# A change to a kernel

A Trainium2 kernel in raw Bass. Each change is traced through the code before it is run; then its result is given, and at the end why.

## The inputs

From the reference program:

~~~python
kernel_name = 'mk_recurrent_d1_jaxref_r8_dc89c3'
~~~

The reference program's inputs, by name, type and shape:

~~~text
L0_attn_x: float32 [8, 512, 128]
L0_attn_Wqkv: float32 [128, 384]
L0_attn_bqkv: float32 [384]
L0_attn_Wg: float32 [128, 341]
L0_attn_bg: float32 [341]
L0_attn_Wu: float32 [128, 341]
L0_attn_bu: float32 [341]
L0_attn_Wd: float32 [341, 128]
L0_attn_bd: float32 [128]
L0_attn_g1: float32 [128]
L0_attn_b1: float32 [128]
L0_attn_g2: float32 [128]
L0_attn_b2: float32 [128]
L0_ffn_cn_w1: float32 [128, 128]
L0_ffn_cn_b1: float32 [128]
L0_ffn_cn_w2: float32 [128, 64]
L0_ffn_cn_b2: float32 [64]
L0_ffn_cn_w3: float32 [64, 32]
L0_ffn_cn_b3: float32 [32]
L0_ffn_cn_w4: float32 [32, 1]
L0_ffn_cn_b4: float32 [1]
L0_ffn_gc_w1: float32 [128, 64]
L0_ffn_gc_b1: float32 [64]
L0_ffn_gc_w2: float32 [64, 32]
L0_ffn_gc_b2: float32 [32]
L0_ffn_gc_w3: float32 [32, 1]
L0_ffn_gc_b3: float32 [1]
L0_ffn_adaptive_range: float32 [1]
~~~

## The kernel

This version passes the check below. Parts that the changes do not touch are left out, as marked.

~~~python
from contextlib import ExitStack
import concourse.bass as bass
from concourse import mybir
F32 = mybir.dt.float32
F32R = mybir.dt.float32r
BF16 = mybir.dt.bfloat16
ALU = mybir.AluOpType
ACT = mybir.ActivationFunctionType
P = 128
BATCHES, SEQ, D = 8, 512, 128
TILES = SEQ // P
NTILE = BATCHES * TILES
HID = 2 * 512 // 3
CHUNKS = -(-HID // P)
CHUNK_ROWS = [min(P, HID - c * P) for c in range(CHUNKS)]
ACT_NORMS = 5
DOWN_ROWS = CHUNK_ROWS[:-1] + [CHUNK_ROWS[-1] + 2]
EARLY = 2
X1_SLOTS = {0: 5, 8: 6, 9: 7}
PAIRS = BATCHES // 2
CYCLES = 3
HALVES = ((0, 1), (2, 3))
NORM_AFTER = ((0, 1), (1, 2))
SLOTS = CYCLES * PAIRS
LN_EPS, ATTN_EPS = 1e-5, 1e-6
BASE_COUPLING, W_GLOBAL, W_TOKEN = 0.1, 0.7, 0.3
BLK = D // 4
OFFSET = 0.25
WARM = 8
COLS = ["bq", "bk", "bv", "bd", "cn_b1", "cn_b2", "cn_b3", "cn_b4", "range", "gc_b1", "gc_b2", "gc_b3", "g1", "b1"] + \
    [f"bg{c}" for c in range(CHUNKS)] + [f"bu{c}" for c in range(CHUNKS)]
COL = {name: i for i, name in enumerate(COLS)}
SMALL = {"cn_w2": 64, "cn_w3": 64, "cn_w4": 4, "gc_w1": 64, "gc_w2": 32, "gc_w3": P, "eye": P}
SMALL_AT = {n: sum(list(SMALL.values())[:i]) for i, n in enumerate(SMALL)}
EYE = SMALL_AT["eye"]
def gated_block(nc, x, w_first, w_small, w_ffn, w_down, cols, rows, out):
    x_dram = x.rearrange("b (p t) d -> b p (t d)", t=TILES)
    out_dram = out.rearrange("b (p t) d -> b p (t d)", t=TILES)
    with ExitStack() as ctx:
        def sb(name, shape, dt=F32):
            return ctx.enter_context(nc.sbuf_tensor(name, shape, dt))
        def sem(name):
            return ctx.enter_context(nc.semaphore(name))
# ... lines 44 to 61 left out
        def sm(name, rows_=P):
            return small[0:rows_, SMALL_AT[name]:SMALL_AT[name] + SMALL[name]]
# ... lines 64 to 66 left out
        tx_tok = sb("tx_tok", [P, BATCHES, TILES, D])
        pq = sb("pq", [P, NTILE, 2, D])
        r_tok = sb("r_tok", [P, NTILE, D])
        r_flat = r_tok[:, :, :].rearrange("p n d -> p (n d)")
        first_raw = r_flat[:, 0:640]
# ... lines 72 to 74 left out
        x1g = sb("x1g", [P, BATCHES, TILES, D])
        x1_hi, x1_lo = sb("x1_hi", [P, BATCHES, SEQ], F32R), sb("x1_lo", [P, BATCHES, SEQ], F32R)
        xT_hi, xT_lo = sb("xT_hi", [P, 2, SEQ], F32R), sb("xT_lo", [P, 2, SEQ], F32R)
        q_stage = sb("q_stage", [P, 2, 2, SEQ])
        eq, qf = q_stage[:, 0], q_stage[:, 1]
        h1 = q_stage
# ... lines 81 to 83 left out
        u1, x1n = sb("u1", [P, 2, TILES, D]), sb("x1n", [P, 2, TILES, D])
        h2, h3 = sb("h2", [P, 2, SEQ]), sb("h3", [P, 2, SEQ // 2])
        pq_flat = pq[:, :, :, :].rearrange("p n a d -> p (n a d)")
        def in_pq(at, n):
            return pq_flat[:, at * SEQ:(at + n) * SEQ]
        hid = [in_pq(3 * i, 3).rearrange("p (c n) -> p c n", c=CHUNKS) for i in range(2)]
        sg = [in_pq(6 + i, 1) for i in range(2)]
# ... lines 91 to 100 left out
        rden = sb("rden", [P, BATCHES, TILES])
        sums, ctx_sum = sb("sums", [P, 2, BATCHES]), sb("ctx_sum", [P, BATCHES])
        sum_hi, sum_lo = sums[:, 0], sums[:, 1]
        half_sums = sb("half_sums", [P, 2, 2])
        gh1, gh2, gt = sb("gh1", [P, BATCHES]), sb("gh2", [P, BATCHES]), sb("gt", [P, BATCHES])
# ... lines 106 to 109 left out
        bank = [ctx.enter_context(nc.psum_tensor(f"bank{i}", [P, SEQ], F32)) for i in range(6)]
        bank67 = ctx.enter_context(nc.psum_tensor("bank67", [P, TILES, SEQ // 2], F32))
# ... lines 112 to 114 left out
        ps_h1, ps_h2 = [bank[3], bank[4]], [bank[1], bank[2]]
        ps_h3 = bank[5][:, 0:SEQ // 2]
        ps_warm = bank67[:, 0, 0:D]
        ps_w, ps_wq = bank[1], bank[5][:, 0:D]
# ... lines 119 to 136 left out
        ffn_hi_ready, pool_const, cols_ready, consts_ready = sem("ffn_hi_ready"), sem("pool_const"), sem("cols_ready"), sem("consts_ready")
        warm_ready, nm0_ready, xT0_ps, xT0_hi_ready, sums_ready, std0_ready = [
            sem(n) for n in ("warm_ready", "nm0_ready", "xT0_ps", "xT0_hi_ready", "sums_ready", "std0_ready")]
        centre_ready, shifted_ready, diag_ready, w_ps, rstd0_ready = [
            sem(n) for n in ("centre_ready", "shifted_ready", "diag_ready", "w_ps", "rstd0_ready")]
# ... lines 142 to 146 left out
        xn_ready, tx_ready = sem("xn_ready"), sem("tx_ready")
        xT_ps, xT_hi_ready, xT_lo_ready = sem("xT_ps"), sem("xT_hi_ready"), sem("xT_lo_ready")
        q_ps, eq_ready, qf_ready = sem("q_ps"), sem("eq_ready"), sem("qf_ready")
        k_ps, ek_ready, kf_ready, v_ready, pq_ready = [sem(n) for n in ("k_ps", "ek_ready", "kf_ready", "v_ready", "pq_ready")]
        kv_ps, kv_ready, num_ps, u1_ready = sem("kv_ps"), sem("kv_ready"), sem("num_ps"), sem("u1_ready")
        den_ready, rden_ready, x1n_ready, x1T_ps, x1_hi_ready, x1_lo_ready, x1g_ready = [
            sem(n) for n in ("den_ready", "rden_ready", "x1n_ready", "x1T_ps", "x1_hi_ready", "x1_lo_ready", "x1g_ready")]
        ctx_ready, gf_ps, gf_act, base_ready = sem("ctx_ready"), sem("gf_ps"), sem("gf_act"), sem("base_ready")
        h1_ps, h1_ready, h2_ps, h2_ready = sem("h1_ps"), sem("h1_ready"), sem("h2_ps"), sem("h2_ready")
        h3_ps, h3_ready, z_ps, tt_ready = sem("h3_ps"), sem("h3_ready"), sem("z_ps"), sem("tt_ready")
# ... lines 157 to 164 left out
        def gate_of(n):
            return bank[1] if n == 2 else ps_gate[n % 2]
        def up_of(n):
            return bank[2] if n == 2 else ps_up[n % 2]
# ... lines 169 to 175 left out
            sp.dma_start(small[:, 0:EYE], w_small[:, 0:EYE]).then_inc(small_loaded, 16)
            sp.dma_start(row[:], rows.to_broadcast([P, row.shape[1]])).then_inc(rows_loaded, 16)
            sp.dma_start(ffn_raw[:], w_ffn).then_inc(ffn_loaded, 16)
            sp.dma_start(wd[:], w_down).then_inc(down_loaded, 16)
            for b in range(3, BATCHES):
                sp.dma_start(x_tok[:, b], x_dram[b]).then_inc(x_loaded[b], 16)
            for b in range(BATCHES):
                if b == 0:
                    sp.wait_ge(xn0_ready, TILES)
                else:
                    sp.wait_ge(xn_ready, b)
                for to, frm in ((0, 2 * BLK), (2 * BLK, 0)):
                    sp.dma_start(tx_tok[:, b, :, to:to + 2 * BLK],
                                 xn_tok[:, b, :, frm:frm + 2 * BLK]).then_inc(blocks_moved[b], 16)
            for b in range(BATCHES - 2):
                sp.wait_ge(y_ready, b + 1)
                sp.dma_start(out_dram[b], yb[b % 2]).then_inc(y_stored[b % 2], 16)
            def store_last(half):
                b = BATCHES - 1
                tiles = HALVES[half]
                sp.wait_ge(y_last, half + 1)
                sp.dma_start(out_dram[b][:, tiles[0] * D:(tiles[-1] + 1) * D],
                             u2[b % 2][:, tiles[0]:tiles[-1] + 1].rearrange("p t d -> p (t d)")).then_inc(y_stored[b % 2], 16)
            store_last(0)
            store_last(1)
            sp.wait_ge(y_stored[0], 16 * (BATCHES // 2))
            sp.wait_ge(y_stored[1], 16 * (BATCHES // 2 + 1))
        @block.gpsimd
        def _(pool):
            steps = [0]
            def link(ins):
                steps[0] += 1
                ins.then_inc(pool_step, 1)
                pool.wait_ge(pool_step, steps[0])
            def power(i, b):
                pool.wait_ge(mv_ready[i], b + 1)
                pool.tensor_scalar(nm[i][:, b], mv[i][:, b, :, 0], -1.0, 0.0, ALU.mult, ALU.add)
                link(pool.tensor_scalar(ve[i][:, b], mv[i][:, b, :, 1], 1.0, LN_EPS, ALU.mult, ALU.add))
                return pool.tensor_tensor(rstd[i][:, b], ve[i][:, b], minus_half[:], ALU.pow)
            def norm_x(b):
                link(power(0, b))
                for t in range(TILES):
                    last = pool.tensor_scalar(xn_tok[:, b, t], x_tok[:, b, t], nm[0][:, b, t:t + 1],
                                              rstd[0][:, b, t:t + 1], ALU.add, ALU.mult)
                last.then_inc(xn_ready, 1)
            def rstd_of(i, b):
                link(power(i, b))
                pool.tensor_tensor(nmr[i][:, b], nm[i][:, b], rstd[i][:, b], ALU.mult).then_inc(rstd_ready[i], 1)
            def multiply_rows(b, tiles, wanted):
                pool.wait_ge(un_ready, wanted)
                ts = slice(tiles[0], tiles[-1] + 1)
                return pool.tensor_tensor(yb[b % 2][:, ts], un[b % 2][:, ts], tx_tok[:, b, ts], ALU.mult)
            def add_rows_to(b, tiles):
                ts = slice(tiles[0], tiles[-1] + 1)
                return pool.tensor_tensor(yb[b % 2][:, ts], yb[b % 2][:, ts], x_tok[:, b, ts], ALU.add)
            def norm_x1(b):
                pool.wait_ge(rstd_ready[1], b + 1)
                pool.wait_ge(x1n_ready, b)
                pool.wait_ge(x1T_ps, b - 1)
                pool.wait_ge(x1g_ready, b - 1)
                for t in range(TILES):
                    last = pool.tensor_scalar(x1n[:, b % 2, t], u1[:, b % 2, t], nm[1][:, b, t:t + 1],
                                              rstd[1][:, b, t:t + 1], ALU.add, ALU.mult)
                last.then_inc(x1n_ready, 1)
            def scale_x1(b):
                pool.wait_ge(x1n_ready, b + 1)
                if b == 0:
                    pool.wait_ge(rows_loaded, 16)
                pool.tensor_tensor(x1g[:, b], x1n[:, b % 2], row_g1.unsqueeze(1).to_broadcast([P, TILES, D]),
                                   ALU.mult).then_inc(x1g_ready, 1)
            def negate_twisted(b):
                pool.wait_ge(blocks_moved[b], 32)
                middle = tx_tok[:, b, :, BLK:3 * BLK]
                pool.tensor_scalar(middle, middle, -1.0, 0.0, ALU.mult, ALU.add).then_inc(tx_ready, 1)
            def scalars_2(j):
                pool.wait_ge(cpl_ready, PAIRS + j + 1)
                c0, c1 = [cpl[:, j + PAIRS * n].rearrange("p a t -> p (a t)") for n in range(2)]
                a1, b1, t0 = [ab[:, j, i] for i in (0, 1, 4)]
                link(pool.tensor_tensor(t0, c0, c1, ALU.mult))
                pool.tensor_scalar(a1, t0, -1.0, 1.0, ALU.mult, ALU.add)
                link(pool.tensor_tensor(b1, c0, c1, ALU.add))
            def scalars_3(j):
                pool.wait_ge(cpl_ready, 2 * PAIRS + j + 1)
                c2 = cpl[:, j + 2 * PAIRS].rearrange("p a t -> p (a t)")
                a1, b1, a, b, t0, t1 = [ab[:, j, i] for i in range(6)]
                pool.tensor_tensor(t1, c2, b1, ALU.mult)
                link(pool.tensor_tensor(t0, c2, a1, ALU.mult))
                pool.tensor_tensor(a, a1, t1, ALU.subtract)
                pool.tensor_tensor(b, b1, t0, ALU.add).then_inc(ab_ready, 1)
            def gate_rows(b):
                pool.wait_ge(g_ready, b + 1)
                pool.tensor_tensor(tx_tok[:, b], xn_tok[:, b], row_g2.unsqueeze(1).to_broadcast([P, TILES, D]),
                                   ALU.mult)
                link(pool.tensor_tensor(xn_tok[:, b], xn_tok[:, b],
                                        row_b2.unsqueeze(1).to_broadcast([P, TILES, D]), ALU.mult))
                pool.tensor_tensor(x_tok[:, b], x_tok[:, b], xn_tok[:, b], ALU.add).then_inc(mn_ready, 1)
            pool.memset(minus_half[:], -0.5).then_inc(pool_const, 1)
            pool.wait_ge(pool_const, 1)
            pool.wait_ge(cols_loaded, 16)
            pool.tensor_scalar(bias_col[:], col[:, 0:2], 1.0, 1.0, ALU.mult, ALU.add).then_inc(shifted_ready, 1)
            norm_x(1)
            for b in range(BATCHES + 2):
                if b + 2 < BATCHES:
                    norm_x(b + 2)
                if b >= 2:
                    rstd_of(1, b - 2)
                if b - 2 >= ACT_NORMS:
                    norm_x1(b - 2)
                if 3 <= b < BATCHES + 1:
                    scale_x1(b - 3)
                for done in {6: (0, 1, 2), 7: (3, 4, 5), 8: (6,), 9: (7,)}.get(b, ()):
                    negate_twisted(done)
            for j in range(PAIRS):
                scalars_2(j)
            pool.wait_ge(r_ready, 2 * (PAIRS + 2))
            for i in range(2):
                pool.memset(hid[i][64:P, CHUNKS - 1], 1.0).then_inc(hid_ones, 1)
            pool.wait_ge(hid_ones, 2)
            for j in range(PAIRS):
                scalars_3(j)
                if j < 2:
                    scale_x1(BATCHES - 2 + j)
            gate_rows(0)
            gate_rows(1)
            for b in range(1, BATCHES - 1):
                gate_rows(b + 1)
                rstd_of(2, b - 1)
            b = BATCHES - 3
            pool.wait_ge(y_ready, b)
            pool.wait_ge(mn_ready, BATCHES)
            pool.wait_ge(y_stored[b % 2], 16 * (b // 2))
            link(multiply_rows(b, range(TILES), b + 1))
            add_rows_to(b, range(TILES)).then_inc(y_ready, 1)
            b = BATCHES - 2
            pool.wait_ge(mv_ready[2], b + 2)
            link(pool.tensor_scalar(nm[2][:, b], mv[2][:, b, :, 0], -1.0, 0.0, ALU.mult, ALU.add))
            pool.wait_ge(late_ready, 1)
            pool.tensor_tensor(nmr[2][:, b], nm[2][:, b], rstd[2][:, b], ALU.mult).then_inc(rstd_ready[2], 1)
            pool.wait_ge(y_stored[b % 2], 16 * (b // 2))
            multiply_rows(b, (0,), b + 1)
            link(multiply_rows(b, (1,), b + 2))
            add_rows_to(b, HALVES[0]).then_inc(y6_half, 1)
            link(multiply_rows(b, HALVES[1], b + 3))
            add_rows_to(b, HALVES[1]).then_inc(y_ready, 1)
        @block.scalar
        def _(act):
            def hi_x(b):
                act.wait_ge(xT_ps, b)
                if b >= 2:
                    act.wait_ge(k_ps, TILES * (b - 1))
                act.activation(xT_hi[:, b % 2], ps_xT[:], ACT.Identity, bias=offset[:, 0:1],
                               accum_out=sum_hi[:, b:b + 1]).then_inc(xT_hi_ready, 1)
            def hi_first(half):
                act.wait_ge(xT0_ps, half + 1)
                act.activation(xT_hi[:, 0, 2 * P * half:2 * P * (half + 1)], ps_xT0[half], ACT.Identity,
                               bias=offset[:, 0:1], accum_out=half_sums[:, half, 0:1]).then_inc(xT0_hi_ready, 1)
            def exp_q(b):
                act.wait_ge(q_ps, b + 1)
                if b >= 2:
                    act.wait_ge(qf_ready, b - 1)
                act.activation(eq[:, b % 2], ps_q[:], ACT.Exp, bias=minus_one[:, 0:1]).then_inc(eq_ready, 1)
            def token_tile(n):
                act.wait_ge(k_ps, n + 1)
                if n >= 3:
                    act.wait_ge(kf_ready, n - 2)
                act.activation(ek[:, n % 3], ps_k[n % 3][:, 0:D], ACT.Exp, bias=minus_one[:, 0:1]).then_inc(ek_ready, 1)
                if n >= 3:
                    act.wait_ge(kv_ps, n - 2)
                act.copy(v1[:, n % 3, 0:D], ps_k[n % 3][:, D:2 * D]).then_inc(v_ready, 1)
                act.copy(pq[:, n].rearrange("p a d -> p (a d)"), ps_k[n % 3][:, 2 * D:4 * D]).then_inc(pq_ready, 1)
            def norm_1(b, tiles=range(TILES)):
                act.wait_ge(rstd_ready[1], b + 1)
                if b >= 2:
                    act.wait_ge(x1T_ps, b - 1)
                    act.wait_ge(x1g_ready, b - 1)
                for t in tiles:
                    last = act.activation(x1n[:, b % 2, t], u1[:, b % 2, t], ACT.Identity,
                                          scale=rstd[1][:, b, t:t + 1], bias=nmr[1][:, b, t:t + 1])
                if tiles[-1] == TILES - 1:
                    last.then_inc(x1n_ready, 1)
            def hi_x1(b):
                act.wait_ge(x1T_ps, b + 1)
                act.copy(x1_hi[:, b], ps_x1T[b // 7]).then_inc(x1_hi_ready, 1)
            def global_act(i):
                act.wait_ge(gf_ps, i + 1)
                if i == 2:
                    act.activation(gt[:], ps_gf[:, 2], ACT.Tanh, scale=0.5, bias=half_gb3[:, 0:1]).then_inc(gf_act, 1)
                else:
                    m, dst, name = ((64, gh1, "gc_b1"), (32, gh2, "gc_b2"))[i]
                    act.activation(dst[0:m], ps_gf[0:m, i], ACT.Gelu, scale=1.0 / SEQ if i == 0 else 1.0,
                                   bias=col[0:m, COL[name]:COL[name] + 1]).then_inc(gf_act, 1)
            def gelu_1(s, pars=(0, 1)):
                for par in pars:
                    m = 2 * s + par
                    act.wait_ge(h1_ps, m + 1)
                    if s >= 2:
                        act.wait_ge(h2_ps, s - 1)
                    act.activation(h1[:, s % 2, par], ps_h1[par][:], ACT.Gelu,
                                   scale=-1.0 if s >= 2 * PAIRS else 1.0, bias=col[:, COL["cn_b1"]:COL["cn_b1"] + 1]).then_inc(h1_ready, 1)
            def gelu_2(s):
                act.wait_ge(h2_ps, s + 1)
                if s >= 2:
                    act.wait_ge(h3_ps, s - 1)
                for ch in range(2):
                    cs = slice(ch * 256, (ch + 1) * 256)
                    act.activation(h2[:, s % 2, cs], ps_h2[s % 2][:, cs], ACT.Gelu,
                                   bias=col[:, COL["cn_b2"]:COL["cn_b2"] + 1]).then_inc(h2_ready, 1)
            def gelu_3(s):
                act.wait_ge(h3_ps, s + 1)
                if s >= 2:
                    act.wait_ge(z_ps, s - 1)
                act.activation(h3[:, s % 2], ps_h3, ACT.Gelu,
                               bias=col[:, COL["cn_b3"]:COL["cn_b3"] + 1]).then_inc(h3_ready, 1)
            def tanh_z(s):
                act.wait_ge(z_ps, s + 1)
                act.activation(tt[:, s].rearrange("p par (ch u) -> p u ch par", ch=2),
                               ps_z[:, s].rearrange("p (u ch par) -> p u ch par", u=2, ch=2), ACT.Tanh,
                               bias=half_b4[:, 0:1], scale=0.5).then_inc(tt_ready, 1)
            def coupling(s):
                j = s % PAIRS
                act.wait_ge(tt_ready, s + 1)
                if s == 0:
                    act.wait_ge(base_ready, 1)
                for par in range(2):
                    last = act.activation(cpl[:, s, par], tt[:, s, par], ACT.Identity, scale=gain[:, 1:2],
                                          bias=base[:, 2 * j + par:2 * j + par + 1])
                last.then_inc(cpl_ready, 1)
            def scale_xn(b):
                act.wait_ge(ab_ready, b // 2 + 1)
                if b == EARLY:
                    act.wait_ge(tt_ready, SLOTS)
                else:
                    act.wait_ge(o_ready, b)
                for t in range(TILES):
                    i = TILES * (b % 2) + t
                    last = act.mul(ps_ax[:, t], xn_tok[:, b, t], ab[:, b // 2, 2, i:i + 1])
                last.then_inc(ax_ready, 1)
            def silu_o(b):
                act.wait_ge(o_ready, b + 1)
                act.activation(xn_tok[:, b], xn_tok[:, b], ACT.Silu).then_inc(g_ready, 1)
            def silu_gate(n):
                b, c = divmod(n, CHUNKS)
                act.wait_ge(gate_ps, n + 1)
                if n >= 2:
                    act.wait_ge(hid_ready, n - 1)
                if n == 0:
                    act.wait_ge(bffn_ready, 1)
                m = CHUNK_ROWS[c]
                act.activation(sg[n % 2][0:m], gate_of(n)[0:m], ACT.Silu,
                               bias=bffn[0:m, c:c + 1]).then_inc(sg_ready, 1)
            def norm_2(b, tiles=range(TILES)):
                act.wait_ge(rstd_ready[2], b + 1)
                if 1 <= b < BATCHES - 3:
                    act.wait_ge(y_ready, b)
                for t in tiles:
                    last = act.activation(un[b % 2][:, t] if b >= BATCHES - 3 else ps_un[:, t], u2[b % 2][:, t],
                                          ACT.Identity, scale=rstd[2][:, b, t:t + 1], bias=nmr[2][:, b, t:t + 1])
                    if t == TILES - 1 or (b == BATCHES - 2 and t < 2):
                        last.then_inc(un_ready, 1)
            def root(b, tiles, half):
                act.wait_ge(mv_ready[2], b + half + 2)
                ts = slice(tiles[0], tiles[-1] + 1)
                act.activation(std[:, b % 2, ts], mv[2][:, b, ts, 1], ACT.Sqrt, bias=eps[:, 0:1]).then_inc(root_ready, 1)
# ... lines 439 to 530 left out
        def _(dve):
            steps = [0]
            def mark(ins):
                steps[0] += 1
                ins.then_inc(dve_step, 1)
                return ins
            def link(ins):
                mark(ins)
                dve.wait_ge(dve_step, steps[0])
            def measure(i, b, src, tiles=range(TILES)):
                for t in tiles:
                    last = dve.bn_stats(st[i][:, b, t], src[:, t])
                last.then_inc(st_ready[i], 1)
            def measure_part(b, tiles):
                for t in tiles:
                    last = dve.bn_stats(st[0][:, b, t], x_tok[:, b, t])
                return last
            def moments(i, b, tiles=range(TILES), half=0):
                dve.wait_ge(st_ready[i], b + half + 1)
                for t in tiles:
                    last = dve.bn_aggr(mv[i][:, b, t], st[i][:, b, t])
                last.then_inc(mv_ready[i], 1)
            def stats(i, b, src):
                measure(i, b, src)
                moments(i, b)
            def stats_x(b):
                dve.wait_ge(x_loaded[b], 16)
                stats(0, b, x_tok[:, b])
            def norm_first(b):
                dve.wait_ge(std0_ready, 1)
                dve.reciprocal(rstd[0][:, b], std0[:]).then_inc(rstd0_ready, 1)
                dve.wait_ge(rstd0_ready, 1)
                dve.wait_ge(nm0_ready, 1)
                for t in range(TILES):
                    dve.tensor_scalar(xn_tok[:, b, t], x_tok[:, b, t], nm[0][:, b, t:t + 1],
                                      rstd[0][:, b, t:t + 1], ALU.add, ALU.mult).then_inc(xn0_ready, 1)
            def lo_first(half):
                dve.wait_ge(xT0_hi_ready, half + 1)
                cs = slice(2 * P * half, 2 * P * (half + 1))
                ins = dve.scalar_tensor_tensor(out=xT_lo[:, 0, cs], in0=ps_xT0[half], scalar=offset[:, 0:1],
                                               in1=xT_hi[:, 0, cs].bitcast(F32), op0=ALU.add, op1=ALU.subtract,
                                               accum_out=half_sums[:, half, 1:2])
                if half:
                    ins.then_inc(xT_lo_ready, 1)
            def lo_x(b):
                dve.wait_ge(xT_hi_ready, b)
                if b >= 2:
                    dve.wait_ge(k_ps, TILES * (b - 1))
                dve.scalar_tensor_tensor(out=xT_lo[:, b % 2], in0=ps_xT[:], scalar=offset[:, 0:1],
                                         in1=xT_hi[:, b % 2].bitcast(F32), op0=ALU.add, op1=ALU.subtract,
                                         accum_out=sum_lo[:, b:b + 1]).then_inc(xT_lo_ready, 1)
            def feature_q(b):
                dve.wait_ge(eq_ready, b + 1)
                if b >= 2:
                    dve.wait_ge(num_ps, b - 1)
                dve.scalar_tensor_tensor(out=qf[:, b % 2], in0=eq[:, b % 2], scalar=1.0, in1=ps_q[:],
                                         op0=ALU.min, op1=ALU.max).then_inc(qf_ready, 1)
            def feature_k(n):
                dve.wait_ge(pq_ready, n + 1)
                if n >= 3:
                    dve.wait_ge(kv_ps, n - 2)
                dve.scalar_tensor_tensor(out=kf[:, n % 3], in0=ek[:, n % 3], scalar=1.0, in1=ps_k[n % 3][:, 0:D],
                                         op0=ALU.min, op1=ALU.max).then_inc(kf_ready, 1)
            def copy_kv(b):
                dve.wait_ge(kv_ps, TILES * (b + 1))
                if b >= 2:
                    dve.wait_ge(num_ps, b - 1)
                dve.tensor_copy(kv_sb[:, b % 2], ps_kv[:, 0:D + 1]).then_inc(kv_ready, 1)
            def add_eps(b):
                dve.wait_ge(num_ps, b + 1)
                dve.tensor_scalar(den[:, b], ps_num[:, :, D], ATTN_EPS, None, ALU.add).then_inc(den_ready, 1)
            def invert_den(b):
                dve.wait_ge(den_ready, b + 1)
                dve.reciprocal(rden[:, b], den[:, b]).then_inc(rden_ready, 1)
            def attend(b):
                dve.wait_ge(rden_ready, b + 1)
                if b >= 2:
                    dve.wait_ge(x1n_ready, b - 1)
                for t in range(TILES):
                    last = dve.scalar_tensor_tensor(out=u1[:, b % 2, t], in0=ps_num[:, t, 0:D],
                                                    scalar=rden[:, b, t:t + 1], in1=xn_tok[:, b, t],
                                                    op0=ALU.mult, op1=ALU.add)
                last.then_inc(u1_ready, 1)
            def measure_u1(b):
                dve.wait_ge(u1_ready, b + 1)
                measure(1, b, u1[:, b % 2])
            def stats_u1(b):
                measure_u1(b)
                moments(1, b)
            def lo_x1(b):
                dve.wait_ge(x1_hi_ready, b + 1)
                dve.tensor_tensor(x1_lo[:, b], ps_x1T[b // 7], x1_hi[:, b].bitcast(F32), ALU.subtract).then_inc(x1_lo_ready, 1)
            def coupling(s):
                j = s % PAIRS
                dve.wait_ge(tt_ready, s + 1)
                dve.scalar_tensor_tensor(out=cpl[:, s], in0=tt[:, s], scalar=gain[:, 1:2],
                                         in1=base[:, 2 * j:2 * j + 2].unsqueeze(2).to_broadcast([P, 2, TILES]),
                                         op0=ALU.mult, op1=ALU.add).then_inc(cpl_ready, 1)
            def next_r(s):
                cycle, j = divmod(s, PAIRS)
                dve.wait_ge(cpl_ready, s + 1)
                for i in range(2 * TILES):
                    if cycle == 1 and i % TILES == 0:
                        dve.wait_ge(s_ready, 2 * j + i // TILES + 1)
                    n = 2 * TILES * j + i
                    c = cpl[:, s, i // TILES, i % TILES:i % TILES + 1]
                    if cycle == 0:
                        ins = dve.scalar_tensor_tensor(out=r_tok[:, n], in0=pq[:, n, 1], scalar=c, in1=pq[:, n, 0],
                                                       op0=ALU.mult, op1=ALU.add)
                    else:
                        ins = dve.scalar_tensor_tensor(out=r_tok[:, n], in0=pq[:, n, 1], scalar=c, in1=r_tok[:, n],
                                                       op0=ALU.mult, op1=ALU.subtract)
                    if i % TILES == TILES - 1:
                        ins.then_inc(r_ready, 1)
            def minus_s(b):
                j, par = divmod(b, 2)
                dve.wait_ge(r_ready, b + 1)
                for t in range(TILES):
                    n = TILES * b + t
                    last = dve.scalar_tensor_tensor(out=pq[:, n, 1], in0=pq[:, n, 0], scalar=cpl[:, j, par, t:t + 1],
                                                    in1=pq[:, n, 1], op0=ALU.mult, op1=ALU.subtract)
                last.then_inc(s_ready, 1)
# ... lines 653 to 666 left out
            def o3(b):
                j = b // 2
                dve.wait_ge(ax_ready, b - EARLY + 1)
                for t in range(TILES):
                    i = TILES * (b % 2) + t
                    last = dve.scalar_tensor_tensor(out=xn_tok[:, b, t], in0=tx_tok[:, b, t],
                                                    scalar=ab[:, j, 3, i:i + 1], in1=ps_ax[:, t],
                                                    op0=ALU.mult, op1=ALU.add)
                last.then_inc(o_ready, 1)
# ... lines 676 to 687 left out
            def residual_2(b):
                dve.wait_ge(down_ps, b + 1)
                dve.wait_ge(x1g_ready, b + 1)
                if b >= 2:
                    dve.wait_ge(un_ready, b - 1)
                dve.tensor_tensor(u2[b % 2], ps_down[b % 2][:].rearrange("p (t d) -> p t d", t=TILES), x1g[:, b],
                                  ALU.add).then_inc(u2_ready, 1)
                dve.wait_ge(u2_ready, b + 1)
                stats(2, b, u2[b % 2])
# ... lines 697 to 710 left out
            def rstd_6():
                dve.wait_ge(root_ready, 1)
                dve.reciprocal(rstd[2][:, BATCHES - 2], std[:, 0]).then_inc(late_ready, 1)
            def rstd_last(half):
                b = BATCHES - 1
                tiles = HALVES[half]
                ts = slice(tiles[0], tiles[-1] + 1)
                dve.wait_ge(root_ready, 2 + half)
                dve.reciprocal(rstd[2][:, b, ts], std[:, b % 2, ts]).then_inc(late_ready, 1)
            def residual_last(half):
                b = BATCHES - 1
                dve.wait_ge(down_ps, BATCHES + half + 1)
                if half == 0:
                    dve.wait_ge(x1g_ready, BATCHES)
                for t in HALVES[half]:
                    last = dve.tensor_tensor(ps_last[t][:, 0:D], ps_last[t][:, 0:D], x1g[:, b, t], ALU.add)
                last.then_inc(u2_ready, 1)
            def measure_last(half):
                dve.wait_ge(u2_ready, BATCHES + half + 1)
                for t in HALVES[half]:
                    last = dve.bn_stats(st[2][:, BATCHES - 1, t], ps_last[t][:, 0:D])
                last.then_inc(st_ready[2], 1)
            def finish(b):
                dve.wait_ge(un_ready, b + 1)
                dve.wait_ge(mn_ready, b + 1)
                if b >= 2:
                    dve.wait_ge(y_stored[b % 2], 16 * (b // 2))
                link(dve.tensor_tensor(ps_un, ps_un, tx_tok[:, b], ALU.mult))
                dve.tensor_tensor(yb[b % 2], ps_un, x_tok[:, b], ALU.add).then_inc(y_ready, 1)
            def centre_last(t):
                b = BATCHES - 1
                dve.wait_ge(mv_ready[2], BATCHES + t // 2 + 1)
                if t == 0:
                    dve.wait_ge(mn_ready, BATCHES)
                dve.scalar_tensor_tensor(out=ps_last[t][:, 0:D], in0=ps_last[t][:, 0:D],
                                         scalar=mv[2][:, b, t, 0:1], in1=tx_tok[:, b, t],
                                         op0=ALU.subtract, op1=ALU.mult).then_inc(centred, 1)
            def finish_last(t):
                b = BATCHES - 1
                dve.wait_ge(centred, t + 1)
                dve.wait_ge(late_ready, 2 + t // 2)
                last = dve.scalar_tensor_tensor(out=u2[b % 2][:, t], in0=ps_last[t][:, 0:D],
                                                scalar=rstd[2][:, b, t:t + 1], in1=x_tok[:, b, t],
                                                op0=ALU.mult, op1=ALU.add)
                if t % 2:
                    last.then_inc(y_last, 1)
            def bias_rows():
                dve.wait_ge(mix_zero, 1)
                for i, name in enumerate(("bd", "b1")):
                    last = dve.tensor_copy(mix[:, CHUNK_ROWS[-1] + i:CHUNK_ROWS[-1] + i + 1],
                                           col[:, COL[name]:COL[name] + 1])
                last.then_inc(mix_ready, 1)
            def small_columns():
                bias_rows()
                dve.tensor_scalar(half_b4[:], col[:, COL["cn_b4"]:COL["cn_b4"] + 1], 0.5, None, ALU.mult)
                dve.tensor_scalar(half_gb3[:], col[:, COL["gc_b3"]:COL["gc_b3"] + 1], 0.5, None, ALU.mult)
                dve.tensor_scalar(gain[:, 0:1], col[:, COL["range"]:COL["range"] + 1], W_GLOBAL, None, ALU.mult)
                dve.tensor_scalar(gain[:, 1:2], col[:, COL["range"]:COL["range"] + 1], W_TOKEN, None,
                                  ALU.mult).then_inc(cols_ready, 1)
            def add_rows():
                dve.wait_ge(mix_ps, 1)
                dve.wait_ge(down_loaded, 16)
                dve.tensor_tensor(wd[:, CHUNKS - 1], wd[:, CHUNKS - 1], ps_wd, ALU.add).then_inc(wd_ready, 1)
            dve.memset(spread, 1.0 / (D * OFFSET)).then_inc(warm_ready, 1)
            dve.memset(minus_one[:], -1.0)
            dve.memset(v1[:, :, D:D + 1], 1.0)
            dve.memset(mix, 0.0).then_inc(mix_zero, 1)
            dve.memset(eps[:], LN_EPS)
            dve.memset(offset[:], OFFSET)
            dve.memset(minus_mean[:], -1.0 / D)
            dve.memset(bias_diag[:, 2 * D:3 * D], 0.0)
            for i, s in enumerate((-1.0, 1.0, 1.0, -1.0)):
                dve.memset(minus_mean_sign[BLK * i:BLK * (i + 1)], -s / D)
                last = dve.memset(sign[BLK * i:BLK * (i + 1)], s)
            last.then_inc(consts_ready, 1)
            dve.wait_ge(consts_ready, 1)
            stats_x(0)
            dve.wait_ge(mv_ready[0], 1)
            dve.tensor_scalar(nm[0][:, 0], mv[0][:, 0, :, 0], -1.0, None, ALU.mult).then_inc(nm0_ready, 1)
            norm_first(0)
            dve.wait_ge(x_loaded[1], 16)
            measure(0, 1, x_tok[:, 1])
            moments(0, 1)
            dve.wait_ge(first_hi_ready, 1)
            dve.tensor_tensor(first_lo[:, 4 * D:5 * D], ps_wq, first_hi[:, 4 * D:5 * D].bitcast(F32),
                              ALU.subtract).then_inc(first_ready, 1)
            lo_first(0)
            lo_first(1)
            dve.wait_ge(first_hi_ready, 2)
            dve.tensor_tensor(first_lo[:, 0:4 * D], ps_w[:], first_hi[:, 0:4 * D].bitcast(F32),
                              ALU.subtract).then_inc(first_ready, 1)
            dve.wait_ge(x_loaded[2], 16)
            measure_part(2, (0, 1, 2))
            for b in range(BATCHES):
                if b >= 2:
                    add_eps(b - 2)
                feature_q(b)
                if b >= 2:
                    invert_den(b - 2)
                feature_k(TILES * b)
                if b == 0:
                    measure_part(2, (3,)).then_inc(st_ready[0], 1)
                    moments(0, 2)
                if b >= 1:
                    copy_kv(b - 1)
                if b >= 2:
                    attend(b - 2)
                feature_k(TILES * b + 1)
                if b == BATCHES - 1:
                    dve.wait_ge(sums_ready, 1)
                    dve.wait_ge(xT_lo_ready, BATCHES)
                    dve.scalar_tensor_tensor(out=ctx_sum[:], in0=sum_hi, scalar=-OFFSET * SEQ, in1=sum_lo,
                                             op0=ALU.add, op1=ALU.add).then_inc(ctx_ready, 1)
                if b == 0:
                    small_columns()
                if 1 <= b < BATCHES - 1:
                    lo_x(b + 1)
                if b >= 2:
                    measure_u1(b - 2)
                feature_k(TILES * b + 2)
                if b == 0:
                    lo_x(1)
                if b >= 2:
                    moments(1, b - 2)
                feature_k(TILES * b + 3)
                if b + 3 < BATCHES:
                    dve.wait_ge(x_loaded[b + 3], 16)
                    measure(0, b + 3, x_tok[:, b + 3])
                if 3 <= b < BATCHES - 1:
                    lo_x1(b - 3)
                if b + 3 < BATCHES:
                    moments(0, b + 3)
                if b == 0:
                    dve.wait_ge(xT_lo_ready, 1)
                    dve.tensor_tensor(sums[:, :, 0], half_sums[:, 0], half_sums[:, 1], ALU.add).then_inc(sums_ready, 1)
                    add_rows()
                if b == 1:
                    dve.wait_ge(ffn_hi_ready, 1)
                    dve.scalar_tensor_tensor(out=ffn_lo[:], in0=ffn_raw[:], scalar=col[:, COL["g1"]:COL["g1"] + 1],
                                             in1=ffn_hi[:].bitcast(F32), op0=ALU.mult,
                                             op1=ALU.subtract).then_inc(ffn_ready, 1)
            add_eps(BATCHES - 2)
            invert_den(BATCHES - 2)
            attend(BATCHES - 2)
            copy_kv(BATCHES - 1)
            lo_x1(BATCHES - 4)
            stats_u1(BATCHES - 2)
            add_eps(BATCHES - 1)
            invert_den(BATCHES - 1)
            attend(BATCHES - 1)
            for c, m in enumerate(CHUNK_ROWS):
                last = dve.tensor_tensor(bffn[0:m, c::CHUNKS], ps_bf[0:m, c::CHUNKS],
                                         col[0:m, COL["bg0"] + c::CHUNKS], ALU.add)
            last.then_inc(bffn_ready, 1)
            stats_u1(BATCHES - 1)
            lo_x1(BATCHES - 3)
            dve.wait_ge(gf_act, 3)
            dve.tensor_scalar(base[:], gt[:], gain[:, 0:1], BASE_COUPLING, ALU.mult, ALU.add).then_inc(base_ready, 1)
            for s in range(SLOTS):
                if s < 2 * PAIRS:
                    next_r(s)
                else:
                    coupling(s)
                if s < BATCHES - 1:
                    minus_s(s)
                if s == BATCHES - 2:
                    minus_s(BATCHES - 1)
                if s in (BATCHES - 1, BATCHES):
# ... lines 879 to 912 left out
            rstd_last(1)
            centre_last(3)
            finish_last(2)
            finish_last(3)
        @block.tensor
        def _(pe):
            def transposes(dst, src):
                for t in range(TILES):
                    last = pe.transpose(dst[:, t * P:(t + 1) * P], src[:, t], eye)
                return last
            def centre_weights():
                pe.wait_ge(centre_ready, 2)
                pe.wait_ge(first_loaded, 16)
                pe.matmul(ps_wq, centre, first_raw[:, 4 * D:5 * D], start=True, stop=False)
                pe.matmul(ps_w[:, 3 * D:4 * D], centre_sign, first_raw[:, 3 * D:4 * D], start=True, stop=True)
                pe.matmul(ps_w[:, 0:3 * D], centre, first_raw[:, 0:3 * D], start=True, stop=False)
                pe.wait_ge(diag_ready, 1)
                pe.matmul(ps_wq, spread, bias_diag[:, 3 * D:4 * D], start=False, stop=True).then_inc(w_ps, 1)
                pe.matmul(ps_w[:, 0:3 * D], spread, bias_diag[:, 0:3 * D], start=False, stop=True).then_inc(w_ps, 1)
            def warm_up(count):
                for _ in range(count):
                    pe.matmul(ps_warm, spread, spread, start=True, stop=True)
            def transpose_first():
                for t in range(TILES):
                    pe.wait_ge(xn0_ready, t + 1)
                    last = pe.transpose(ps_xT0[t // 2][:, t % 2 * P:(t % 2 + 1) * P], xn_tok[:, 0, t], eye)
                    if t in (1, 3):
                        last.then_inc(xT0_ps, 1)
            def transpose_x(b):
                pe.wait_ge(xn_ready, b)
                if b >= 1:
                    pe.wait_ge(xT_lo_ready, b)
                if b >= 5:
                    pe.wait_ge(x1_lo_ready, b - 4)
                transposes(ps_xT, xn_tok[:, b]).then_inc(xT_ps, 1)
            def project_q(b):
                if b == 0:
                    pe.wait_ge(xT0_hi_ready, 2)
                    pe.wait_ge(first_ready, 1)
                else:
                    pe.wait_ge(xT_hi_ready, b)
                if b >= 1:
                    pe.wait_ge(qf_ready, b)
                hi, lo = xT_hi[:, b % 2], xT_lo[:, b % 2]
                wq = slice(4 * D, 5 * D)
                pe.matmul(ps_q[:], first_hi[:, wq], hi, start=True, stop=False)
                pe.matmul(ps_q[:], first_lo[:, wq], hi, start=False, stop=False)
                pe.wait_ge(xT_lo_ready, b + 1)
                pe.matmul(ps_q[:], first_hi[:, wq], lo, start=False, stop=True).then_inc(q_ps, 1)
            def project_tokens(n):
                b, t = divmod(n, TILES)
                if n == 0:
                    pe.wait_ge(first_hi_ready, 2)
                if n >= 3:
                    pe.wait_ge(kf_ready, n - 2)
                dst = ps_k[n % 3]
                hi, lo = xT_hi[:, b % 2, t * P:(t + 1) * P], xT_lo[:, b % 2, t * P:(t + 1) * P]
                pe.matmul(dst[:], hi, first_hi[:, 0:4 * D], start=True, stop=False)
                pe.matmul(dst[:], lo, first_hi[:, 0:4 * D], start=False, stop=False)
                if n == 0:
                    pe.wait_ge(first_ready, 2)
                pe.matmul(dst[:], hi, first_lo[:, 0:4 * D], start=False, stop=True).then_inc(k_ps, 1)
            def sum_kv(n):
                b, t = divmod(n, TILES)
                pe.wait_ge(kf_ready, n + 1)
                pe.wait_ge(v_ready, n + 1)
                if t == 0 and b >= 1:
                    pe.wait_ge(kv_ready, b)
                pe.matmul(ps_kv[:, 0:D + 1], kf[:, n % 3], v1[:, n % 3], start=(t == 0),
                          stop=(t == TILES - 1)).then_inc(kv_ps, 1)
            def numerator(b):
                pe.wait_ge(kv_ready, b + 1)
                pe.wait_ge(qf_ready, b + 1)
                if b >= 1:
                    pe.wait_ge(u1_ready, b)
                else:
                    pe.wait_ge(wd_ready, 1)
                for t in range(TILES):
                    last = pe.matmul(ps_num[:, t, 0:D + 1], qf[:, b % 2, t * P:(t + 1) * P], kv_sb[:, b % 2],
                                     start=True, stop=True)
                if 2 <= b < 2 + CHUNKS:
                    if b == 2:
                        pe.wait_ge(ffn_loaded, 16)
                        pe.wait_ge(cols_loaded, 16)
                    last = ffn_bias(b - 2)
                last.then_inc(num_ps, 1)
            def transpose_x1(b):
                pe.wait_ge(x1n_ready, b + 1)
                if 1 <= b < BATCHES - 1:
                    pe.wait_ge(x1_lo_ready, b)
                pe.wait_ge(xT_lo_ready, min(b + 5, BATCHES))
                transposes(ps_x1T[b // 7], x1n[:, b % 2]).then_inc(x1T_ps, 1)
            def layer_1(s, pars=(0, 1)):
                cycle, j = divmod(s, PAIRS)
                for par in pars:
                    m = 2 * s + par
                    if cycle >= 1:
                        pe.wait_ge(r_ready, m - 2 * PAIRS + 1)
                    if m >= 2:
                        pe.wait_ge(h1_ready, m - 1)
                    n0 = 2 * TILES * j + TILES * par
                    src = pq[:, n0:n0 + TILES, 0] if cycle == 0 else r_tok[:, n0:n0 + TILES]
                    transposes(ps_h1[par], src).then_inc(h1_ps, 1)
            def layer_2(s):
                pe.wait_ge(h1_ready, 2 * s + 2)
                if s >= 2:
                    pe.wait_ge(h2_ready, 2 * (s - 1))
                for par in range(2):
                    last = pe.matmul(ps_h2[s % 2][64 * par:64 * par + 64, :], sm("cn_w2"), h1[:, s % 2, par],
                                     start=True, stop=True)
                last.then_inc(h2_ps, 1)
# ... lines 1024 to 1044 left out
            def global_layer(i):
                if i == 0:
                    pe.wait_ge(ctx_ready, 1)
                    pe.matmul(ps_gf[0:64, 0], sm("gc_w1"), ctx_sum[:], start=True, stop=True).then_inc(gf_ps, 1)
                else:
                    pe.wait_ge(gf_act, i)
                    k, m, src, w = ((64, 32, gh1, "gc_w2"), (32, P, gh2, "gc_w3"))[i - 1]
                    pe.matmul(ps_gf[0:m, i], sm(w, k), src[0:k], start=True, stop=True).then_inc(gf_ps, 1)
            def ffn_bias(c):
                for k in range(2):
                    m = CHUNK_ROWS[c]
                    last = pe.matmul(ps_bf[0:m, k * CHUNKS + c:k * CHUNKS + c + 1],
                                     ffn_raw[:, k * HID + c * P:k * HID + c * P + m],
                                     col[:, COL["b1"]:COL["b1"] + 1], start=True, stop=True)
                return last
            def turn_rows():
                pe.wait_ge(mix_ready, 1)
                pe.matmul(ps_wd, mix, eye, start=True, stop=True).then_inc(mix_ps, 1)
# ... lines 1063 to 1087 left out
            def down_6(half):
                b = BATCHES - 2
                if half == 0:
                    pe.wait_ge(hid_ready, CHUNKS * (b + 1))
                    pe.wait_ge(u2_ready, b - 1)
                else:
                    pe.wait_ge(y_ready, b - 1)
                for t in HALVES[half]:
                    for c, m in enumerate(DOWN_ROWS):
                        last = pe.matmul(ps_down_6[half][:, t * P:(t + 1) * P], hid[b % 2][0:m, c, t * P:(t + 1) * P],
                                         wd[0:m, c], start=(c == 0), stop=(c == CHUNKS - 1))
                last.then_inc(down_ps, 1)
            def down_last():
                b = BATCHES - 1
                for half, tiles in enumerate(HALVES):
                    for t in tiles:
                        if t == 0:
                            pe.wait_ge(u2_ready, b - 1)
                        if t == 1:
                            pe.wait_ge(o_ready, BATCHES)
                        if t == 2:
                            pe.wait_ge(hid_ready, CHUNKS * (b + 1) - 1)
                        for c in range(CHUNKS - 1):
                            pe.wait_ge(hid_ready, CHUNKS * b + c + 1)
                            m = DOWN_ROWS[c]
                            pe.matmul(ps_last[t][:, 0:D], hid[b % 2][0:m, c, t * P:(t + 1) * P], wd[0:m, c],
                                      start=(c == 0), stop=False)
                    pe.wait_ge(hid_ready, CHUNKS * (b + 1))
                    c = CHUNKS - 1
                    m = DOWN_ROWS[c]
                    for t in tiles:
                        last = pe.matmul(ps_last[t][:, 0:D], hid[b % 2][0:m, c, t * P:(t + 1) * P], wd[0:m, c],
                                         start=False, stop=True)
                    last.then_inc(down_ps, 1)
            pe.wait_ge(warm_ready, 1)
            warm_up(WARM)
            pe.wait_ge(consts_ready, 1)
            centre_weights()
            pe.wait_ge(eye_loaded, 16)
            transpose_first()
            for b in range(BATCHES):
                project_q(b)
                for t in range(TILES):
                    n = TILES * b + t
                    project_tokens(n)
                    if n >= 2:
                        sum_kv(n - 2)
                    if t == (1 if b else 2) and b + 1 < BATCHES:
                        transpose_x(b + 1)
                    if n == TILES - 1:
                        turn_rows()
                    if t == 3 and b >= 1:
                        numerator(b - 1)
                    if t == 3 and b >= 3:
                        transpose_x1(b - 3)
            sum_kv(NTILE - 2)
            sum_kv(NTILE - 1)
            pe.wait_ge(qf_ready, BATCHES)
            pe.wait_ge(small_loaded, 16)
            global_layer(0)
            pe.wait_ge(kf_ready, NTILE)
            layer_1(0)
            numerator(BATCHES - 1)
            global_layer(1)
            layer_1(1)
            global_layer(2)
            for s in range(SLOTS - 2):
                if s == 1:
                    pe.wait_ge(gf_act, 3)
                layer_2(s)
                if s in X1_SLOTS:
                    transpose_x1(X1_SLOTS[s])
                if s >= 1:
                    layer_4(s - 1)
                layer_1(s + 2, (0,))
                layer_3(s)
                layer_1(s + 2, (1,))
            layer_2(SLOTS - 2)
            layer_4(SLOTS - 3)
            layer_2(SLOTS - 1)
            pe.wait_ge(h1_ready, 2 * SLOTS)
            pe.wait_ge(ffn_ready, 1)
            pe.wait_ge(x1_lo_ready, BATCHES)
            layer_3(SLOTS - 2)
            gate_up(0, (0,))
            layer_4(SLOTS - 2)
            layer_3(SLOTS - 1)
            gate_up(0, (1,))
            layer_4(SLOTS - 1)
            gate_up(1)
            pe.wait_ge(h2_ready, 2 * SLOTS)
            gate_up(2)
            pe.wait_ge(down_loaded, 16)
            for b in range(1, BATCHES):
                for c in range(CHUNKS):
                    gate_up(CHUNKS * b + c)
                    if c >= 1 and b < BATCHES - 1:
                        down(b - 1, HALVES[c - 1])
                    elif c >= 1:
                        down_6(c - 1)
            down_last()
def kernel(**inputs):
    import numpy as np
    import concourse.bacc as bacc
    from concourse.bass_utils import run_bass_kernel_spmd
    a = {k: np.asarray(v) for k, v in inputs.items()}
    w = {k.split("_", 2)[2]: v for k, v in a.items() if k.startswith("L0_ffn")}
    t = {k.split("_", 2)[2]: v for k, v in a.items() if k.startswith("L0_attn")}
    f32 = np.float32
    def padded(v, rows, at=0):
        out = np.zeros((rows,) + v.shape[1:], f32)
        out[at:at + v.shape[0]] = v
        return out
    wqkv = t["Wqkv"]
    w_first = np.concatenate([wqkv[:, D:3 * D], w["cn_w1"],
                              np.concatenate([w["cn_w1"][2 * BLK:], w["cn_w1"][:2 * BLK]]), wqkv[:, 0:D]], axis=1)
    w3 = np.zeros((P, 64), f32)
# ... lines 1205 to 1213 left out
    cols = [w["cn_b1"], np.tile(w["cn_b2"], 2), np.tile(w["cn_b3"], 4), np.repeat(w["cn_b4"], P),
# ... lines 1215 to 1224 left out
    for name, v in sent.items():
        v = np.ascontiguousarray(v)
        arrays[f"in_{name}"] = v
        args.append(nc.dram_tensor(f"in_{name}", v.shape, mybir.dt.from_np(v.dtype), kind="ExternalInput").ap())
    out = nc.dram_tensor("out", sent["x"].shape, F32, kind="ExternalOutput").ap()
# ... lines 1230 to 1233 left out
~~~

## The check

Each version is built for the chip and then run in the instruction-level simulator with its race detector on. The run must end, and the outputs must be finite and agree with the reference within bounds. A version can fail by a data race, a semaphore race, a deadlock, NaN or inf, wrong values, a read of memory that it has not written, or a refusal by the build. The simulator fills memory that was never written with NaN and refuses most reads of bytes that still belong to an earlier tile.

## Change 1, to the kernel above

~~~diff
--- before.py
+++ after.py
@@ -228,6 +228,12 @@
             def add_rows_to(b, tiles):
                 ts = slice(tiles[0], tiles[-1] + 1)
                 return pool.tensor_tensor(yb[b % 2][:, ts], yb[b % 2][:, ts], x_tok[:, b, ts], ALU.add)
+            def join_sums():
+                pool.wait_ge(sums_ready, 1)
+                pool.wait_ge(xT_hi_ready, BATCHES - 1)
+                pool.wait_ge(xT_lo_ready, BATCHES)
+                link(pool.tensor_scalar(ctx_sum[:], sum_hi, -OFFSET * SEQ, 0.0, ALU.add, ALU.add))
+                pool.tensor_tensor(ctx_sum[:], ctx_sum[:], sum_lo, ALU.add).then_inc(ctx_ready, 1)
             def norm_x1(b):
                 pool.wait_ge(rstd_ready[1], b + 1)
                 pool.wait_ge(x1n_ready, b)
@@ -277,6 +283,8 @@
             for b in range(BATCHES + 2):
                 if b + 2 < BATCHES:
                     norm_x(b + 2)
+                if b == BATCHES - 1:
+                    join_sums()
                 if b >= 2:
                     rstd_of(1, b - 2)
                 if b - 2 >= ACT_NORMS:
@@ -586,7 +594,7 @@
                 dve.scalar_tensor_tensor(out=qf[:, b % 2], in0=eq[:, b % 2], scalar=1.0, in1=ps_q[:],
                                          op0=ALU.min, op1=ALU.max).then_inc(qf_ready, 1)
             def feature_k(n):
-                dve.wait_ge(pq_ready, n + 1)
+                dve.wait_ge(ek_ready, n + 1)
                 if n >= 3:
                     dve.wait_ge(kv_ps, n - 2)
                 dve.scalar_tensor_tensor(out=kf[:, n % 3], in0=ek[:, n % 3], scalar=1.0, in1=ps_k[n % 3][:, 0:D],
@@ -816,11 +824,6 @@
                 if b >= 2:
                     attend(b - 2)
                 feature_k(TILES * b + 1)
-                if b == BATCHES - 1:
-                    dve.wait_ge(sums_ready, 1)
-                    dve.wait_ge(xT_lo_ready, BATCHES)
-                    dve.scalar_tensor_tensor(out=ctx_sum[:], in0=sum_hi, scalar=-OFFSET * SEQ, in1=sum_lo,
-                                             op0=ALU.add, op1=ALU.add).then_inc(ctx_ready, 1)
                 if b == 0:
                     small_columns()
                 if 1 <= b < BATCHES - 1:
@@ -965,6 +968,7 @@
                     pe.wait_ge(first_hi_ready, 2)
                 if n >= 3:
                     pe.wait_ge(kf_ready, n - 2)
+                    pe.wait_ge(pq_ready, n - 2)
                 dst = ps_k[n % 3]
                 hi, lo = xT_hi[:, b % 2, t * P:(t + 1) * P], xT_lo[:, b % 2, t * P:(t + 1) * P]
                 pe.matmul(dst[:], hi, first_hi[:, 0:4 * D], start=True, stop=False)
@@ -1146,6 +1150,7 @@
             pe.wait_ge(small_loaded, 16)
             global_layer(0)
             pe.wait_ge(kf_ready, NTILE)
+            pe.wait_ge(pq_ready, NTILE)
             layer_1(0)
             numerator(BATCHES - 1)
             global_layer(1)
~~~

### Trace

1. The hunks, in order.
- New `join_sums` on GpSimd: waits `sums_ready` 1, `xT_hi_ready` 7, `xT_lo_ready` 8; reads `sum_hi`, `sum_lo`; writes `ctx_sum` twice; increments `pool_step`, `ctx_ready`.
- The Pool loop calls it at `b == 7`, ahead of `rstd_of(1, 5)`.
- `feature_k(n)` on VectorE waits on `ek_ready` n+1 instead of `pq_ready` n+1; touches `ek`, `kf`, `ps_k[n % 3]`.
- The VectorE block that wrote `ctx_sum` at `b == 7` is removed with its waits `sums_ready` 1 and `xT_lo_ready` 8.
- `project_tokens(n)` gains `pe.wait_ge(pq_ready, n - 2)`.
- `pe.wait_ge(pq_ready, NTILE)` is added before `layer_1(0)`.

2. What ScalarE does to `ps_k[n % 3]`. `token_tile(n)` issues three reads of it in a row:
- `act.activation(ek[:, n % 3], ps_k[n % 3][:, 0:D], ACT.Exp, ...).then_inc(ek_ready, 1)`
- `act.copy(v1[:, n % 3, 0:D], ps_k[n % 3][:, D:2 * D]).then_inc(v_ready, 1)`
- `act.copy(pq[:, n]..., ps_k[n % 3][:, 2 * D:4 * D]).then_inc(pq_ready, 1)`

The definition of `ps_k` is left out. The matmul `pe.matmul(dst[:], hi, first_hi[:, 0:4 * D], ...)` with `dst = ps_k[n % 3]` fixes its extent: 4 × 128 = 512 fp32 columns on 128 partitions, 2048 bytes a partition. One matmul output lies within one bank, and a bank holds 2 KiB, so all three column ranges are one bank, on all four quadrants.

3. What VectorE does to that bank. `feature_k(n)` has `in1=ps_k[n % 3][:, 0:D]`. Before the change it waited for `pq_ready` n+1, the increment on the last of the three ScalarE reads, so ScalarE had left the bank. Does another wait still hold it back? The only other wait in the function is `kv_ps >= n - 2` for n ≥ 3, which concerns `sum_kv(n - 3)` and the slot `kf[:, n % 3]`.

Trip n = 0, b = 0. The VectorE stream runs `feature_q(0)`, which waits `eq_ready` 1, then `feature_k(0)`, which waits `ek_ready` 1. `eq_ready` comes from `exp_q(0)`, and says nothing of the copies in `token_tile(0)` unless those stand before it in the ScalarE stream; that stream's order is left out. `project_q(0)` precedes `project_tokens(0)` on TensorE. Once the Exp increments `ek_ready` to 1, VectorE starts reading columns 0:128, and ScalarE goes straight on (no `kv_ps` wait for n < 3) to columns 128:256 and 256:512.

4. Trips that need no left-out line. For n = 2: the waits ahead of `feature_k(2)` on VectorE are `ek_ready` 1, 2, 3, `st_ready[0]`, `mix_zero`, and earlier set-up semaphores. `ek_ready >= 3` is raised by the Exp of `token_tile(2)`, and the two copies of `token_tile(2)` follow it within the function. Nothing VectorE waits on is raised after those copies, except possibly `eq_ready` 1, which would need ScalarE to run three token tiles before `exp_q(0)`. In the other direction ScalarE waits on `kf_ready` only to n − 2, at the top of `token_tile`, so the copies of tile n do not wait for `feature_k(n)`.

Middle trip n = 17 (b = 4, slot 2): VectorE waits `ek_ready` 18 and `kv_ps` 15; ScalarE after the Exp waits `kv_ps` 15. Both are released by the same values and enter `ps_k[2]` together. Last trip n = 31 (slot 1): `ek_ready` 32, `kv_ps` 29, the same pattern.

The Trainium skill, "PSUM — Partial Sum Buffer", states that two engines on one bank and quadrant at once raise a collision error, a ScalarE read against a VectorE read included, and at disjoint columns as well; it tells authors to guard by bank, not by address. VectorE's read of 0:128 and ScalarE's reads of 128:512 are such a pair with no semaphore between them. This is a PSUM bank conflict, on trip after trip.

5. Reuse of the bank by TensorE. `project_tokens(3)` overwrites `ps_k[0]`. It waits `kf_ready` 1 (VectorE's read of tile 0) and now `pq_ready` 1 (the last ScalarE copy of tile 0). The Exp is covered through `kf_ready`, since `feature_k(0)` waited for it. The `v1` copy is covered by `sum_kv(0)`, issued at n = 2, with `pe.wait_ge(v_ready, 1)`. For n = 31: `kf_ready` 29, `pq_ready` 29, tile 28, and 28 % 3 = 31 % 3 = 1. The added wait closes this side.

6. Readers of `pq`. `layer_1(0)` transposes `pq[:, 0:8, 0]` after `pq_ready >= 32`, all 32 increments. On VectorE `next_r` waits on `cpl_ready`, which follows `tt_ready` and `z_ps`, downstream of TensorE work issued after that wait. `layer_3` and `layer_4` are left out. No gap shows in the printed lines.

7. Data for `join_sums`. Column 0 of `sums` is written under `sums_ready` 1. `sum_hi[:, b]` for b = 1..7 comes from `hi_x(b)`; `lo_x(b)` waits `xT_hi_ready` b, so seven increments cover all. `xT_lo_ready` gets one increment from `lo_first(1)` and seven from `lo_x(1..7)`: 8. The `link` orders the first write of `ctx_sum` before the second instruction reads it. `global_layer(0)` waits `ctx_ready` 1, raised by the second. The value (sum_hi − 128 + 0) + sum_lo equals the old one. All operands are fp32 SBUF views, legal for GpSimd. Whether the builder takes the pair add, add is not shown.

8. Can `join_sums` block for ever? It needs `lo_x(7)`, issued in VectorE's b = 6 after `attend(4)`, which waits `x1n_ready` 3, from ScalarE's `norm_1(2)` with `rstd_ready[1]` 3, given by Pool at b = 4. `hi_x(7)` needs `transpose_x(7)`: `xn_ready` 7 from `norm_x(7)` at Pool's b = 5, and `x1_lo_ready` 3 from `lo_x1(2)`, whose chain needs `x1g_ready` 1 from Pool's b = 3. All precede Pool's b = 7. Pool's following `rstd_of(1, 5)` needs `moments(1, 5)` from VectorE's b = 7, later than `lo_x(7)` anyway. No cycle forms.

9. The waits removed from VectorE. `xT_lo_ready` 8 and `sums_ready` 1 guarded the same-engine reads of `sum_lo` and `sums`; that read left with them. `transpose_x1` keeps its own `xT_lo_ready` wait.

10. Weighing. The move of the sum to GpSimd and the two TensorE waits close on quoted lines. The changed wait in `feature_k` leaves VectorE and ScalarE unordered in one PSUM bank; the missing order is structural and arises in the first token tiles, before `join_sums` runs. The accesses are all reads, so the remaining doubt is whether the detector reports a read against a read by bank. The forecast is a failure by PSUM bank conflict on `ps_k`, between `feature_k` and the copies in `token_tile`.

Verdict before the run: it fails with a data race (chance of passing: 17 in 100).

### Result

The version failed with a data race.

~~~text
PsumBankConflict: PSUM bank conflict (core 0): DVE READ(bank3) and the earlier Activation READ(bank3) both use PSUM bank 3, partitions 0-31, and nothing orders them: the earlier instruction is Activation instruction #18 and engine DVE is only synchronized with Activation instructions through #16.
Prior Instruction I-490 : ACT TensorCopy out=[dt.float32@pq_set:[[8192, 128], [1, 256]]] in=[dt.float32@bank3_set+256:[[512, 128], [1, 256]]]  update:S[pq_ready]++1
Current Instruction I-1216 : DVE TensorScalarPtr wait:S[ek_ready]>=1 out=[dt.float32@kf_set:[[384, 128], [1, 128]]] in=[dt.float32@ek_set:[[384, 128], [1, 128]], 1, dt.float32@bank3_set:[[512, 128], [1, 128]]] op0=AluOpType.min reverse0=False op1=AluOpType.max reverse1=False apply_transpose=False is_tensor_scalar_addr=False is_scalar_tensor_tensor=True is_tensor_tensor_scan=False negate_second_output=False  update:S[kf_ready]++1
~~~

## Trying a fix

Steps 3 and 4 found this fault. In bank 3, VectorE I-1216, `feature_k(0)`, waits `ek_ready` 1, Activation instruction #16, but the earlier read I-490 is #18, the copy raising `pq_ready`. The repair must make `feature_k(n)` wait `pq_ready` n+1 for all three ScalarE reads.

~~~diff
--- before.py
+++ after.py
@@ -595,5 +595,5 @@
                                          op0=ALU.min, op1=ALU.max).then_inc(qf_ready, 1)
             def feature_k(n):
-                dve.wait_ge(ek_ready, n + 1)
+                dve.wait_ge(pq_ready, n + 1)
                 if n >= 3:
                     dve.wait_ge(kv_ps, n - 2)
~~~

The restored wait puts all three ScalarE reads of a tile before `feature_k`'s read, and the Exp precedes the counted copy. ScalarE never waits for the same tile's `kf_ready`, so no cycle arises. `join_sums` stays on GpSimd and the TensorE waits stay. The remaining risk is there, hidden by the early stop: an unseen ordering gap left by the two waits removed from VectorE. It looks unlikely. Chance of passing: 88 in 100.

The patched version passed the check.

The pass confirms that `pq_ready` n+1 orders `feature_k` behind ScalarE's reads (not run on a chip), and leaves `join_sums` intact. The patch cures the fault but gives up `feature_k`'s earlier release. With `kf_ready` implying `pq_ready` again, the two added TensorE waits bring no further order. "The repair must" is too strong: a `kf_ready` n+1 wait before the copies would order them too, untested. "ScalarE never waits" rests partly on left-out stream order.

## Why change 1 failed

The deciding rule is in the Trainium skill, "PSUM — Partial Sum Buffer": two engines may not access one bank and quadrant unordered, read against read and at disjoint columns included. Before the change, `dve.wait_ge(pq_ready, n + 1)` in `feature_k` protected these reads. A chip would be harmed when the reads overlap (not run): the same page reports a collision error with status 1004 and wrong data for colliding readers.

The trace in hindsight. Steps 3 and 4 decided it, and what they say of the order within `token_tile` holds. Step 4 is too brief on trip n = 17: ahead of `feature_k(17)`, `copy_kv(3)` already waits `kv_ps` 16, and `attend(2)` waits `x1n_ready` 1, which ScalarE raises in an order that is left out. So its "released by the same values" and its heading "need no left-out line" do not hold for that trip; trip n = 2 carries the argument, apart from the exception on `eq_ready` that step 4 states itself; the message rules that out, since `eq_ready` did not cover even the copies of tile 0. The result settles step 10's doubt: the detector reports a read against a read by bank. It also settles step 3's open point on trip n = 0: `eq_ready` did not cover the copies. The message confirms the extent that step 2 inferred from the matmul. Step 7 left open whether the builder takes the pair add, add; the patched version's pass shows that it does. Steps 6 and 8 rested partly on left-out lines, and the pass showed no gap or deadlock there.

To carry over. When a wait before a PSUM read is moved to an earlier semaphore of another engine, list every access that engine still makes to the same bank and quadrant after that increment, and check that something else orders each one; reads at other columns of the bank count too.
